# A change to a kernel

A Trainium2 kernel in Tile for eight cores. Each change is traced through the code before it is run; then its result is given, and at the end why.

## The inputs

From the reference program:

~~~python
kernel_name = 'mk_macaron_d1_jaxref_r8_867f2d'
_drawn_inputs = setup_float32
def setup_float32(seed: int=0):
    np.random.seed(seed)
    _w = jnp.asarray
    def _L0_attn_setup():
        import jax, jax.numpy as jnp
        import numpy as np
        B, L, D = (2, 256, 128)
        H, HD = (16, 64)
        LD = 32
        key = jax.random.key(0)
        ks = jax.random.split(key, 6)
        s = lambda fan_in: 1.0 / np.sqrt(fan_in)
        x_bld = jax.random.normal(ks[0], (B, L, D), dtype=jnp.float32)
        Wq = jax.random.normal(ks[1], (D, H, HD), dtype=jnp.float32) * s(D)
        Wkv_down = jax.random.normal(ks[2], (D, LD), dtype=jnp.float32) * s(D)
        Wk_up = jax.random.normal(ks[3], (LD, H, HD), dtype=jnp.float32) * s(LD)
        Wv_up = jax.random.normal(ks[4], (LD, H, HD), dtype=jnp.float32) * s(LD)
        Wout = jax.random.normal(ks[5], (H, HD, D), dtype=jnp.float32) * s(H * HD)
        return {'x_bld': x_bld, 'Wq': Wq, 'Wkv_down': Wkv_down, 'Wk_up': Wk_up, 'Wv_up': Wv_up, 'Wout': Wout}
    _L0_attn_in = _L0_attn_setup()
    def _L0_ffn_setup():
        import jax, jax.numpy as jnp
        import numpy as np
        INT4_QMAX = 7.0
        def simulate_quantize_int4(w):
            scale = jnp.max(jnp.abs(w)) / INT4_QMAX
            q = jnp.clip(jnp.round(w / scale), -8.0, 7.0)
            return q * scale
        key = jax.random.key(0)
        k_x, k_w, k_bias, k_a, k_b = jax.random.split(key, 5)
        d_in, features, rank = (128, 128, 16)
        x = jax.random.normal(k_x, (4, 1024, d_in), dtype=jnp.float32)
        kernel = jax.random.normal(k_w, (d_in, features), dtype=jnp.float32)
        bias = jax.random.normal(k_bias, (features,), dtype=jnp.float32)
        a = jax.random.normal(k_a, (d_in, rank), dtype=jnp.float32) * (1.0 / np.sqrt(d_in))
        b = jax.random.normal(k_b, (rank, features), dtype=jnp.float32) * 0.01
        return {'x': x, 'kernel': kernel, 'bias': bias, 'a': a, 'b': b}
    _L0_ffn_in = _L0_ffn_setup()
    _d = {'L0_attn_x_bld': _L0_attn_in['x_bld'], 'L0_attn_Wq': _L0_attn_in['Wq'], 'L0_attn_Wkv_down': _L0_attn_in['Wkv_down'], 'L0_attn_Wk_up': _L0_attn_in['Wk_up'], 'L0_attn_Wv_up': _L0_attn_in['Wv_up'], 'L0_attn_Wout': _L0_attn_in['Wout'], 'L0_ffn_kernel': _L0_ffn_in['kernel'], 'L0_ffn_bias': _L0_ffn_in['bias'], 'L0_ffn_a': _L0_ffn_in['a'], 'L0_ffn_b': _L0_ffn_in['b']}
    _x0 = _d['L0_attn_x_bld']
    _d['L0_attn_x_bld'] = jax.random.normal(jax.random.fold_in(jax.random.key(0), 1), (16, 512, 128), dtype=_x0.dtype)
    del _x0
    return _d
def setup_float32(seed=0):
    import zlib
    import numpy as np
    out = dict(_drawn_inputs(seed))
    spreads = {}
    factors = {'L0_ffn_a': 8.0, 'L0_ffn_b': 8.0}
    for name, (base, spread) in spreads.items():
        noise = np.random.default_rng([zlib.crc32(name.encode()), seed]).standard_normal(out[name].shape)
        drawn = base * np.exp(spread * noise) if base else spread * noise
        out[name] = jnp.asarray(drawn.astype(out[name].dtype))
    for name, factor in factors.items():
        out[name] = (out[name] * factor).astype(out[name].dtype)
    return out
def setup_inputs():
    return {k: jnp.asarray(v).astype(jnp.bfloat16) for k, v in setup_float32(0).items()}
~~~

## The kernel

This version passes the check below.

~~~python
import concourse.bass as bass
from concourse import mybir
from concourse.libnrt import PhysicalAddress, get_dma_mask_from_physical, logical_to_physical_core_id
BF = mybir.dt.bfloat16
F32 = mybir.dt.float32
ALU = mybir.AluOpType
ACTF = mybir.ActivationFunctionType
AX = mybir.AxisListType
NT = 8
MAGIC = 12582912.0
R7 = 0.14285714924335479736328125
def input_shard_spec():
    return {"L0_attn_x_bld": (("core_a", "core_b", "hbm"), None, None)}
def kernel(tc, ins, outs):
    nc = tc.nc
    out = outs[0]
    x = ins["L0_attn_x_bld"]
    Wq, Wkv = ins["L0_attn_Wq"], ins["L0_attn_Wkv_down"]
    Wk, Wv, Wo = ins["L0_attn_Wk_up"], ins["L0_attn_Wv_up"], ins["L0_attn_Wout"]
    kern, bias, la, lb = ins["L0_ffn_kernel"], ins["L0_ffn_bias"], ins["L0_ffn_a"], ins["L0_ffn_b"]
    V, S, G, PE = nc.vector, nc.scalar, nc.gpsimd, nc.tensor
    with tc.sbuf_pool(name="cst", bufs=1) as cst, \
         tc.sbuf_pool(name="wk", bufs=5) as wk, \
         tc.sbuf_pool(name="pp", bufs=6) as pp, \
         tc.sbuf_pool(name="fb", bufs=2) as fb, \
         tc.psum_pool(name="ps", bufs=2) as ps, \
         tc.psum_pool(name="py", bufs=2) as py, \
         tc.psum_pool(name="pm", bufs=2) as pm:
        def m_tile(shape, dt, name):
            return pm.tile(shape, dt, name=name, tag="m")
        x_sb = cst.tile([128, NT, 128], BF, name="x_sb")
        xv = x.rearrange("b (t p) d -> p (b t) d", p=128)
        kern_sb = cst.tile([128, 128], BF, name="kern_sb")
        wq_sb = cst.tile([128, 8, 128], BF, name="wq_sb")
        wk_sb = cst.tile([32, 8, 128], BF, name="wk_sb")
        a_sb = cst.tile([128, 16], BF, name="a_sb")
        b_sb = cst.tile([16, 128], BF, name="b_sb")
        wkv_sb = cst.tile([128, 32], BF, name="wkv_sb")
        bias_bc = cst.tile([128, 128], BF, name="bias_bc")
        wv_sb = cst.tile([32, 8, 128], BF, name="wv_sb")
        wo_sb = cst.tile([128, 8, 128], BF, name="wo_sb")
        nc.sync.dma_start(out=kern_sb[:], in_=kern[:, :])
        S.dma_start(out=x_sb[:, 0:4, :], in_=xv[:, 0:4, :])
        nc.sync.dma_start(out=a_sb[:], in_=la[:, :])
        S.dma_start(out=wk_sb[:], in_=Wk.rearrange("c (p two) k -> c p (two k)", two=2))
        S.preload_act_table_set("natural_log_exp_and_others")
        nc.sync.dma_start(out=b_sb[:], in_=lb[:, :])
        nc.sync.dma_start(out=wq_sb[:], in_=Wq.rearrange("d (p two) k -> d p (two k)", two=2))
        nc.sync.dma_start(out=wkv_sb[:], in_=Wkv[:, :])
        nc.sync.dma_start(out=bias_bc[:], in_=bias.rearrange("(o f) -> o f", o=1).to_broadcast((128, 128)))
        nc.sync.dma_start(out=x_sb[:, 4:8, :], in_=xv[:, 4:8, :])
        nc.sync.dma_start(out=wv_sb[:], in_=Wv.rearrange("c (p two) k -> c p (two k)", two=2))
        nc.sync.dma_start(out=wo_sb[:], in_=Wo.rearrange("(p two) k o -> (two k) p o", two=2))
        ones = cst.tile([128, 128], BF, name="ones")
        ident = cst.tile([128, 128], BF, name="ident")
        cen = cst.tile([128, 128], BF, name="cen")
        wkT = cst.tile([128, 8, 2, 32], BF, name="wkT")
        wkvZ = cst.tile([128, 640], BF, name="wkvZ")
        eps = cst.tile([128, 1], F32, name="eps")
        mhalf = cst.tile([128, 4], F32, name="mhalf")
        v1 = cst.tile([128, NT, 33], BF, name="v1")
        wvT = cst.tile([128, 8, 128], BF, name="wvT")
        recv = cst.tile([128, 8, NT, 128], BF, name="recv")
        warm = cst.tile([128, 512], BF, name="warm")
        recvx = cst.tile([128, 8, NT, 128], BF, name="recvx")
        recvf = cst.tile([1, 8, 1], F32, name="recvf")
        flag = cst.tile([1, 1], F32, name="flag")
        V.memset(warm[:], 0.0)
        V.memset(ones[:], 1.0)
        G.memset(cen[:], -1.0 / 128)
        G.affine_select(out=ident[:], in_=ones[:], pattern=[[-1, 128]], base=0, channel_multiplier=1,
                        compare_op=ALU.is_equal, fill=0.0)
        G.affine_select(out=cen[:], in_=cen[:], pattern=[[-1, 128]], base=0, channel_multiplier=1,
                        compare_op=ALU.not_equal, fill=127.0 / 128)
        V.memset(wkT[:], 0.0)
        V.memset(wkvZ[:], 0.0)
        V.memset(eps[:], 1e-5)
        V.memset(v1[:], 1.0)
        V.memset(mhalf[:], -0.5)
        G.memset(wvT[:], 0.0)
        G.memset(recv[:, :, 7, :], 0.0)
        x1 = cst.tile([128, NT, 128], BF, name="x1")
        xpb = cst.tile([128, NT, 128], F32, name="xpb")
        x1nT = cst.tile([128, NT, 128], BF, name="x1nT")
        xT = cst.tile([128, NT, 128], BF, name="xT")
        latZ = cst.tile([128, NT, 4, 128], BF, name="latZ")
        lat4 = cst.tile([128, NT, 128], BF, name="lat4")
        wkv4 = cst.tile([128, 4, 32], BF, name="wkv4")
        V.memset(latZ[:, 2:4, :, :], 0.0)
        G.memset(latZ[:, 4:8, :, :], 0.0)
        qT = cst.tile([128, 2, 4, 512], BF, name="qT")
        r_all = cst.tile([128, NT, 16], F32, name="r_all")
        weff = cst.tile([128, 128], BF, name="weff")
        wc = cst.tile([128, 128], BF, name="wc")
        hb = cst.tile([128, 128], BF, name="hb")
        wqk = cst.tile([128, 4, 128], BF, name="wqk")
        wvo = cst.tile([128, 4, 128], BF, name="wvo")
        yn_all = cst.tile([128, NT, 4, 4, 32], BF, name="yn_all")
        osb = cst.tile([128, NT, 128], BF, name="osb")
        def small(n):
            return cst.tile([128, 1], F32, name=n)
        def warm_up(n, cols=512):
            for _ in range(n):
                pz = py.tile([128, 512], F32, name="pz", tag="y")
                PE.matmul(pz[:, 0:cols], warm[:, 0:128], warm[:, 0:cols], start=True, stop=True)
        def stats(src, n, mv):
            st = wk.tile([128, 4, 6], F32, name="st")
            for i in range(n):
                V.bn_stats(out=st[:, i, :], in_=src[:, i, :])
            for i in range(n):
                V.bn_aggr(out=mv[:, i, :], in_=st[:, i, :])
        def rstd(mv, n, on_act):
            ve = wk.tile([128, 4], F32, name="ve")
            rs = wk.tile([128, 4], F32, name="rs")
            if on_act:
                S.activation(ve[:, 0:n], mv[:, 0:n, 1], ACTF.Ln, bias=eps[:])
                S.activation(rs[:, 0:n], ve[:, 0:n], ACTF.Exp, scale=-0.5)
            else:
                G.tensor_scalar(out=ve[:, 0:n], in0=mv[:, 0:n, 1], scalar1=1e-5, scalar2=None, op0=ALU.add)
                G.tensor_tensor(out=rs[:, 0:n], in0=ve[:, 0:n], in1=mhalf[:, 0:n], op=ALU.pow)
            return rs
        def new_mv():
            return wk.tile([128, 4, 2], F32, name="mv")
        def norm(src, mv, rs, i, dst):
            V.tensor_scalar(out=dst, in0=src, scalar1=mv[:, i, 0:1], scalar2=rs[:, i:i + 1],
                            op0=ALU.subtract, op1=ALU.mult)
        def ffn_psum(t, w, xt):
            pf = m_tile([128, 128], F32, "pf")
            PE.matmul(pf[:], xt, w[:], start=True, stop=True)
            return pf
        def put_x1(t, pf, rs):
            V.scalar_tensor_tensor(out=x1[:, t, :], in0=pf[:], scalar=rs, in1=xpb[:, t, :], op0=ALU.mult, op1=ALU.add)
        def q_half(t, h):
            pq = m_tile([128, 2, 128], F32, "pq")
            for i in range(2):
                PE.matmul(pq[:, i, :], wqk[:, 2 * h + i, :], x1nT[:, t, :], start=True, stop=True, skip_group_check=True)
            return pq
        def lat_half(t, h, pool=None):
            pl = m_tile([128, 2, 128], F32, "pl") if pool is None else pool.tile([128, 2, 128], F32, name="pl", tag="y")
            for i in range(2):
                j = 2 * h + i
                PE.matmul(pl[:, i, :], wkvZ[:, j * 128:j * 128 + 128], x1nT[:, t, :], start=True, stop=True,
                          skip_group_check=True)
            return pl
        def v_proj(t):
            pvv = m_tile([128, 32], F32, "pvv")
            PE.matmul(pvv[:], x1nT[:, t, :], wkv_sb[:], start=True, stop=True)
            V.tensor_copy(v1[:, t, 0:32], pvv[:])
        def q_cols(t):
            return qT[:, t // 4, :, (t % 4) * 128:(t % 4) * 128 + 128]
        def bias_add(t0, n):
            G.tensor_tensor(out=xpb[:, t0:t0 + n, :], in0=x_sb[:, t0:t0 + n, :],
                            in1=hb[:].unsqueeze(1).to_broadcast((128, n, 128)), op=ALU.add)
        def front1(t0):
            yield 1, 0.55
            ts = slice(t0, t0 + 2)
            c0 = (t0 - 4) * 128
            pf = m_tile([128, 2, 128], F32, "pf2")
            for i in range(2):
                PE.matmul(pf[:, i, :], xT[:, t0 + i, :], wc[:], start=(i == 0), stop=(i == 1), skip_group_check=True)
            for i in range(2):
                put_x1(t0 + i, pf[:, i, :], state["rs4"][:, t0 - 4 + i:t0 - 3 + i])
            if t0 == 6:
                state["x1"] = cc.remote_dma_broadcast_einops(recvx[:], x1[:], remote_sem=cc.sems[5],
                                                             repeat="R p t c -> S p R t c")
            yield 1, 0.6
            mv = new_mv()
            stats(x1[:, ts, :], 2, mv)
            rs = rstd(mv, 2, False)
            yield 3, 0.45
            xn = wk.tile([128, 2, 128], BF, name="xn4")
            for i in range(2):
                norm(x1[:, t0 + i, :], mv, rs, i, xn[:, i, :])
            yield 2, 0.2
            pt2 = m_tile([128, 2, 128], BF, "pt2")
            for i in range(2):
                PE.transpose(pt2[:, i, :], xn[:, i, :], ident[:])
            V.tensor_copy(x1nT[:, ts, :], pt2[:])
            yield 1, 0.33
            xf = x1nT[:, ts, :].rearrange("p t c -> p (t c)")
            pl = m_tile([128, 2, 128], F32, "pl4")
            PE.matmul(pl[:], wkv4[:].rearrange("p r c -> p (r c)"), xf, start=True, stop=True)
            V.tensor_copy(lat4[:, ts, :], pl[:])
            for j in range(4):
                nc.sync.dma_start(out=latZ[32 * j:32 * j + 32, ts, j, :], in_=lat4[32 * j:32 * j + 32, ts, :])
            for g in range(4):
                yield (1 if g % 2 == 0 else 0), 0.33
                pq = m_tile([128, 256], F32, "pq4")
                PE.matmul(pq[:], wqk[:, g, :], xf, start=True, stop=True)
                V.tensor_copy(qT[:, 1, g, c0:c0 + 256], pq[:])
            yield 1, 0.13
            pvv = m_tile([128, 2, 32], F32, "pvv4")
            for i in range(2):
                PE.matmul(pvv[:, i, :], x1nT[:, t0 + i, :], wkv_sb[:], start=(i == 0), stop=(i == 1), skip_group_check=True)
            V.tensor_copy(v1[:, ts, 0:32], pvv[:])
        def tail(ts):
            n, t0, last = len(ts), ts[0], ts[-1] == NT - 1
            ynT = wk.tile([128, 2, 4, 128], BF, name="ynT")
            for k, t in enumerate(ts):
                yield (2 if k == 0 else 1), 0.33
                pt = m_tile([128, 4, 128], BF, "pty")
                for g in range(4):
                    PE.transpose(pt[:, g, :], yn_all[:, t, g, :, :].rearrange("p a c -> p (a c)"), ident[:])
                V.tensor_copy(ynT[:, k, :, :], pt[:])
            yield 1, 0.35 + 0.28 * n
            po = m_tile([128, 2, 128], F32, "pox")
            for k, t in enumerate(ts):
                for g in range(4):
                    PE.matmul(po[:, k, :], ynT[:, k, g, :], wvo[:, g, :], start=(g == 0), stop=(g == 3),
                              skip_group_check=True)
            x2 = wk.tile([128, 2, 128], BF, name="x2")
            V.tensor_tensor(out=x2[:, 0:n, :], in0=po[:, 0:n, :], in1=x1[:, t0:t0 + n, :], op=ALU.add)
            mv = new_mv()
            stats(x2, n, mv)
            rs = rstd(mv, n, last)
            x2b = wk.tile([128, 2, 128], F32, name="x2b")
            hbb = hb[:].unsqueeze(1).to_broadcast((128, n, 128))
            if not last:
                G.tensor_tensor(out=x2b[:, 0:n, :], in0=x2[:, 0:n, :], in1=hbb, op=ALU.add)
            yield 1, 0.2
            pt3 = m_tile([128, 2, 128], BF, "pt3")
            for k in range(n):
                PE.transpose(pt3[:, k, :], x2[:, k, :], ident[:])
            xT3 = wk.tile([128, 2, 128], BF, name="xT3")
            V.tensor_copy(xT3[:, 0:n, :], pt3[:, 0:n, :])
            if last:
                V.tensor_tensor(out=x2b[:, 0:n, :], in0=x2[:, 0:n, :], in1=hbb, op=ALU.add)
            yield 2, 0.27 * n
            pf = m_tile([128, 2, 128], F32, "pf3")
            for k in range(n):
                PE.matmul(pf[:, k, :], xT3[:, k, :], wc[:], start=True, stop=True, skip_group_check=True)
            for k, t in enumerate(ts):
                V.scalar_tensor_tensor(out=osb[:, t, :], in0=pf[:, k, :], scalar=rs[:, k:k + 1], in1=x2b[:, k, :],
                                       op0=ALU.mult, op1=ALU.add)
            if last:
                return
            inc = cc.remote_dma_broadcast_einops(recv[:, :, t0:t0 + n, :], osb[:, t0:t0 + n, :],
                                                 remote_sem=cc.sems[t0 // 2], repeat="R p t c -> S p R t c")
            yield 3, 0.0
            cc.wait_inc(cc.sems[t0 // 2], inc, acquire=[recv[:, :, t0:t0 + n, :]])
            for t in ts:
                nc.sync.dma_start(out=ov[:, :, t, :], in_=recv[:, :, t, :])
        chunks = []
        for t in range(NT):
            for jp in range(2):
                kbs = [t % 4] + list(range(t % 4))
                for i, kb in enumerate(kbs):
                    chunks.append((t // 4, t % 4, jp, kb, i == 0, i == len(kbs) - 1))
        state = {}
        def emit_S(c):
            b, qt, jp, kb, first, last = c
            s = ps.tile([128, 2, 4, 128], F32, name="s")
            for jj in range(2):
                PE.matmul(s[:, jj, :, :], latZ[:, b * 4 + kb, jp * 2 + jj, :],
                          qT[:, b, :, qt * 128:qt * 128 + 128], start=True, stop=True)
            p = pp.tile([128, 2, 4, 128], BF, name="p")
            S.activation(p[:], s[:], ACTF.Exp, scale=0.125)
            if kb == qt:
                G.affine_select(out=p[:], in_=p[:], pattern=[[0, 8], [1, 128]], base=0, channel_multiplier=-1,
                                compare_op=ALU.is_ge, fill=0.0)
            return p
        def emit_AV(c, p):
            b, qt, jp, kb, first, last = c
            t = b * 4 + qt
            if first:
                state["y", t, jp] = py.tile([128, 4, 2, 33], F32, name="y")
            y, yn = state["y", t, jp], yn_all[:, t, :, :, :]
            for g in range(4):
                for jj in range(2):
                    PE.matmul(y[:, g, jj, :], p[:, jj, g, :], v1[:, b * 4 + kb, :],
                              start=first and g == 0 and jj == 0, stop=last and g == 3 and jj == 1,
                              skip_group_check=True)
            if last:
                rr = r_all[:, t, jp * 8:jp * 8 + 8].rearrange("p (g j) -> p g j", g=4)
                V.reciprocal(rr, y[:, :, :, 32])
                V.tensor_tensor(out=yn[:, :, jp * 2:jp * 2 + 2, :], in0=y[:, :, :, 0:32],
                                in1=rr.unsqueeze(3).to_broadcast((128, 4, 2, 32)), op=ALU.mult)
                if jp == 1:
                    if t in (1, 3, 5):
                        tasks.append(Task(tail((t - 1, t)), None))
                    elif t >= 6:
                        tasks.append(Task(tail((t,)), None))
        tasks = []
        clock = [0]
        class Task:
            def __init__(self, gen, tile, after=None):
                self.gen, self.tile, self.after, self.done, self.step = gen, tile, after, False, 0
                gap, self.cost = next(gen)
                self.ready = clock[0] + gap - 1
            def run(self):
                nxt = next(self.gen, None)
                self.step += 1
                if nxt is None:
                    self.done = True
                    tasks.remove(self)
                else:
                    self.ready, self.cost = clock[0] + nxt[0], nxt[1]
        def run_tasks(budget):
            left = 2
            for t in list(tasks):
                while (left and not t.done and t.ready <= clock[0] and (left == 2 or t.cost <= budget + 0.05)
                       and (t.after is None or t.after())):
                    budget -= t.cost
                    left -= 1
                    t.run()
        def need(t):
            for k in list(tasks):
                if k.tile is not None and k.tile <= t:
                    while not k.done:
                        k.run()
        ov = out.rearrange("(r b) (t p) d -> p r (b t) d", r=8, p=128)
        with tc.collective(replica_groups=[list(range(8))], shared_outs=[recv[:], recvx[:], recvf[:]], sems=7) as cc:
          with tc.manual_schedule(engines={mybir.EngineType.PE, mybir.EngineType.Activation, mybir.EngineType.DVE,
                                           mybir.EngineType.SP, mybir.EngineType.Pool}):
            amax = cst.tile([128, 1], BF, name="amax")
            warm_up(4)
            warm_up(1, 256)
            V.tensor_reduce(out=amax[:], in_=kern_sb[:], axis=AX.X, op=ALU.max, apply_absolute_value=True)
            pa = m_tile([1, 128], BF, "pa")
            PE.transpose(pa[:], amax[:], ident[:])
            gmax = cst.tile([1, 1], BF, name="gmax")
            V.tensor_reduce(out=gmax[:], in_=pa[:], axis=AX.X, op=ALU.max)
            warm_up(1)
            pg = m_tile([128, 1], F32, "pg")
            PE.matmul(pg[:], ones[0:1, :], gmax[:], start=True, stop=True)
            pat = m_tile([16, 128], BF, "pat")
            PE.transpose(pat[:], a_sb[:], ident[:])
            aT = cst.tile([16, 128], BF, name="aT")
            S.mul(aT[:], pat[:], 0.5)
            pk = ps.tile([128, 8, 32], BF, name="pk", tag="s")
            for i in range(8):
                PE.transpose(pk[:, i, :], wk_sb[:, i, :], ident[0:32, 0:32])
            S.copy(wkT[0:64, :, 0, :], pk[0:64, :, :])
            S.copy(wkT[64:128, :, 1, :], pk[64:128, :, :])
            ptx = m_tile([128, 3, 128], BF, "ptx3")
            for i in range(1, 4):
                PE.transpose(ptx[:, i - 1, :], x_sb[:, i, :], ident[:])
            warm_up(2, 256)
            rg, gm, s0, e0, e1, scale = small("rg"), small("gm"), small("s0"), small("e0"), small("e1"), small("scale")
            rinv, d0, d1, nd, hs = small("rinv"), small("d0"), small("d1"), small("nd"), small("hs")
            q0 = cst.tile([128, 128], F32, name="q0")
            q1 = cst.tile([128, 128], F32, name="q1")
            V.tensor_copy(gm[:], pg[:])
            V.reciprocal(rg[:], pg[:])
            V.tensor_scalar(out=s0[:], in0=gm[:], scalar1=R7, scalar2=None, op0=ALU.mult)
            V.tensor_scalar(out=rinv[:], in0=rg[:], scalar1=7.0, scalar2=None, op0=ALU.mult)
            V.scalar_tensor_tensor(out=e0[:], in0=s0[:], scalar=-8.0, in1=gm[:], op0=ALU.mult, op1=ALU.add)
            V.tensor_scalar(out=q0[:], in0=kern_sb[:], scalar1=rinv[:], scalar2=384.0, op0=ALU.mult, op1=ALU.add)
            V.tensor_tensor(out=e1[:], in0=e0[:], in1=s0[:], op=ALU.add)
            mv0 = new_mv()
            stats(x_sb[:, 0:1, :], 1, mv0)
            rs0 = rstd(mv0, 1, True)
            S.mul(hb[:], bias_bc[:], 0.5)
            xn0 = cst.tile([128, 128], BF, name="xn0")
            G.tensor_scalar(out=xn0[:], in0=x_sb[:, 0, :], scalar1=mv0[:, 0, 0:1], scalar2=rs0[:, 0:1],
                            op0=ALU.subtract, op1=ALU.mult)
            bias_add(0, 1)
            bias_add(1, 3)
            S.copy(xT[:, 1:4, :], ptx[:])
            wqT = cst.tile([128, 8, 128], BF, name="wqT")
            for half in range(2):
                pt = ps.tile([128, 4, 128], BF, name="ptq", tag="s")
                for i in range(4):
                    PE.transpose(pt[:, i, :], wq_sb[:, half * 4 + i, :], ident[:])
                S.copy(wqT[:, half * 4:half * 4 + 4, :], pt[:])
            V.scalar_tensor_tensor(out=scale[:], in0=e1[:], scalar=R7, in1=s0[:], op0=ALU.mult, op1=ALU.add)
            V.tensor_scalar(out=q0[:], in0=q0[:], scalar1=-384.0, scalar2=None, op0=ALU.add)
            V.scalar_tensor_tensor(out=d0[:], in0=scale[:], scalar=-8.0, in1=gm[:], op0=ALU.mult, op1=ALU.add)
            V.tensor_scalar(out=hs[:], in0=scale[:], scalar1=0.5, scalar2=None, op0=ALU.mult)
            V.tensor_tensor(out=d1[:], in0=d0[:], in1=scale[:], op=ALU.add)
            V.tensor_tensor(out=nd[:], in0=d1[:], in1=rg[:], op=ALU.mult)
            V.scalar_tensor_tensor(out=q1[:], in0=q0[:], scalar=nd[:], in1=q0[:], op0=ALU.mult, op1=ALU.add)
            warm_up(1, 256)
            pt0 = m_tile([128, 128], BF, "pt0")
            PE.transpose(pt0[:], xn0[:], ident[:])
            S.copy(xT[:, 0, :], pt0[:])
            pab = m_tile([128, 128], F32, "pab")
            PE.matmul(pab[:], aT[:], b_sb[:], start=True, stop=True)
            V.tensor_scalar(out=q1[:], in0=q1[:], scalar1=MAGIC, scalar2=-MAGIC, op0=ALU.add, op1=ALU.add)
            V.tensor_scalar(out=q1[:], in0=q1[:], scalar1=-8.0, scalar2=7.0, op0=ALU.max, op1=ALU.min)
            pw = ps.tile([128, 8, 64], F32, name="pw", tag="s")
            for i in range(8):
                PE.matmul(pw[:, i, :], wqT[:, i, :], wkT[:, i, :, :], start=(i == 0), stop=(i == 7), skip_group_check=True)
            S.copy(wqk[:], pw[:].rearrange("p (g i) c -> p g (i c)", g=4))
            V.scalar_tensor_tensor(out=weff[:], in0=q1[:], scalar=hs[:], in1=pab[:], op0=ALU.mult, op1=ALU.add)
            warm_up(2, 128)
            pf0 = ffn_psum(0, weff, xT[:, 0, :])
            pc = m_tile([128, 128], F32, "pc")
            PE.matmul(pc[:], cen[:], weff[:], start=True, stop=True)
            warm_up(3, 256)
            S.copy(wc[:], pc[:])
            mv1 = new_mv()
            st1 = wk.tile([128, 4, 6], F32, name="st")
            V.bn_stats(out=st1[:, 0, :], in_=x_sb[:, 1, :])
            V.bn_stats(out=st1[:, 1, :], in_=x_sb[:, 2, :])
            V.tensor_tensor(out=x1[:, 0, :], in0=pf0[:], in1=xpb[:, 0, :], op=ALU.add)
            V.bn_stats(out=st1[:, 2, :], in_=x_sb[:, 3, :])
            mva = new_mv()
            st2 = wk.tile([128, 4, 6], F32, name="st")
            V.bn_stats(out=st2[:, 0, :], in_=x1[:, 0, :])
            V.bn_aggr(out=mv1[:, 0, :], in_=st1[:, 0, :])
            V.bn_aggr(out=mva[:, 0, :], in_=st2[:, 0, :])
            V.bn_aggr(out=mv1[:, 1, :], in_=st1[:, 1, :])
            V.bn_aggr(out=mv1[:, 2, :], in_=st1[:, 2, :])
            mv4 = cst.tile([128, 4, 2], F32, name="mv4")
            st4 = cst.tile([128, 4, 6], F32, name="st4")
            rsa = rstd(mva, 1, True)
            rs1 = rstd(mv1, 3, True)
            pf = py.tile([128, 3, 128], F32, name="pf123", tag="y")
            for i in range(3):
                PE.matmul(pf[:, i, :], xT[:, 1 + i, :], wc[:], start=(i == 0), stop=(i == 2), skip_group_check=True)
            ptx4 = ps.tile([128, 4, 128], BF, name="ptx4", tag="s")
            for i in range(4):
                PE.transpose(ptx4[:, i, :], x_sb[:, 4 + i, :], ident[:])
            warm_up(3, 256)
            V.tensor_copy(wkvZ[:].rearrange("p (r z) -> p r z", z=160)[:, :, 0:32],
                          wkv_sb[:].unsqueeze(1).to_broadcast((128, 4, 32)))
            V.tensor_copy(wkv4[:], wkv_sb[:].unsqueeze(1).to_broadcast((128, 4, 32)))
            V.bn_stats(out=st4[:, 0, :], in_=x_sb[:, 4, :])
            xn2 = cst.tile([128, 4, 128], BF, name="xn2")
            norm(x1[:, 0, :], mva, rsa, 0, xn2[:, 0, :])
            V.bn_stats(out=st4[:, 1, :], in_=x_sb[:, 5, :])
            put_x1(1, pf[:, 0, :], rs1[:, 0:1])
            mvb = new_mv()
            stats(x1[:, 1:2, :], 1, mvb)
            V.bn_stats(out=st4[:, 2, :], in_=x_sb[:, 6, :])
            pt2 = m_tile([128, 128], BF, "pt2")
            PE.transpose(pt2[:], xn2[:, 0, :], ident[:])
            warm_up(2, 256)
            S.copy(x1nT[:, 0, :], pt2[:])
            S.copy(xT[:, 4:8, :], ptx4[:])
            put_x1(2, pf[:, 1, :], rs1[:, 1:2])
            pqs = [m_tile([128, 2, 128], F32, "pqs") for _ in range(2)]
            for g in range(4):
                PE.matmul(pqs[g // 2][:, g % 2, :], wqk[:, g, :], x1nT[:, 0, :],
                          start=(g % 2 == 0), stop=(g % 2 == 1), skip_group_check=True)
            pls = [ps.tile([128, 2, 128], F32, name="pls", tag="s") for _ in range(2)]
            for j in range(4):
                PE.matmul(pls[j // 2][:, j % 2, :], wkvZ[:, j * 128:j * 128 + 128], x1nT[:, 0, :],
                          start=(j % 2 == 0), stop=(j % 2 == 1), skip_group_check=True)
            warm_up(3, 256)
            S.copy(q_cols(0)[:, 0:2, :], pqs[0][:])
            V.tensor_copy(q_cols(0)[:, 2:4, :], pqs[1][:])
            S.copy(latZ[:, 0, 0:2, :], pls[0][:])
            V.tensor_copy(latZ[:, 0, 2:4, :], pls[1][:])
            rsb = rstd(mvb, 1, True)
            mv2 = new_mv()
            stats(x1[:, 2:3, :], 1, mv2)
            rs2 = rstd(mv2, 1, False)
            norm(x1[:, 1, :], mvb, rsb, 0, xn2[:, 1, :])
            p_0 = emit_S(chunks[0])
            p_1 = emit_S(chunks[1])
            pt2 = py.tile([128, 128], BF, name="pt2b", tag="y")
            PE.transpose(pt2[:], xn2[:, 1, :], ident[:])
            put_x1(3, pf[:, 2, :], rs1[:, 2:3])
            mvc = new_mv()
            stc = wk.tile([128, 4, 6], F32, name="st")
            V.bn_stats(out=stc[:, 0, :], in_=x1[:, 3, :])
            V.tensor_copy(x1nT[:, 1, :], pt2[:])
            V.bn_aggr(out=mvc[:, 0, :], in_=stc[:, 0, :])
            norm(x1[:, 2, :], mv2, rs2, 0, xn2[:, 2, :])
            pqh = [q_half(1, h) for h in range(2)]
            pls = [lat_half(1, h, py) for h in range(2)]
            for h in range(2):
                V.tensor_copy(q_cols(1)[:, 2 * h:2 * h + 2, :], pqh[h][:])
            S.copy(latZ[:, 1, 0:2, :], pls[0][:])
            pt2 = m_tile([128, 128], BF, "pt2")
            PE.transpose(pt2[:], xn2[:, 2, :], ident[:])
            V.tensor_copy(latZ[:, 1, 2:4, :], pls[1][:])
            V.tensor_copy(x1nT[:, 2, :], pt2[:])
            rsc = rstd(mvc, 1, True)
            def make_wvo():
                yield 1, 0.4
                pv = m_tile([128, 8, 32], BF, "pv")
                for i in range(8):
                    PE.transpose(pv[:, i, :], wv_sb[:, i, :], ident[0:32, 0:32])
                for par in range(2):
                    for hh in range(2):
                        V.tensor_copy(wvT[hh * 64:hh * 64 + 64, par::2, par * 64 + hh * 32:par * 64 + hh * 32 + 32],
                                      pv[hh * 64:hh * 64 + 64, par::2, :])
                for h in range(2):
                    yield 1, 0.33
                    po = m_tile([128, 2, 128], F32, "po")
                    for i in range(4):
                        PE.matmul(po[:, i // 2, :], wvT[:, 4 * h + i, :], wo_sb[:, 4 * h + i, :], start=(i == 0),
                                  stop=(i == 3), skip_group_check=True)
                    V.tensor_copy(wvo[:, 2 * h:2 * h + 2, :], po[:])
            def front0(t):
                if t == 3:
                    yield 1, 0.22
                    norm(x1[:, t, :], mvc, rsc, 0, xn2[:, t, :])
                    yield 1, 0.13
                    pt2 = m_tile([128, 128], BF, "pt2")
                    PE.transpose(pt2[:], xn2[:, t, :], ident[:])
                    V.tensor_copy(x1nT[:, t, :], pt2[:])
                else:
                    yield 1, 0.2
                pl = m_tile([128, 128], F32, "pl3")
                PE.matmul(pl[:], wkv4[:].rearrange("p r c -> p (r c)"), x1nT[:, t, :], start=True, stop=True)
                V.tensor_copy(lat4[:, t, :], pl[:])
                for j in range(4):
                    nc.sync.dma_start(out=latZ[32 * j:32 * j + 32, t, j, :], in_=lat4[32 * j:32 * j + 32, t, :])
                for h in range(2):
                    yield 1 - h, 0.33
                    V.tensor_copy(q_cols(t)[:, 2 * h:2 * h + 2, :], q_half(t, h)[:])
                yield 1, 0.1
                v_proj(t)
            clock[0] = 2
            f3 = Task(front0(3), 3, lambda: clock[0] > 3)
            f4 = Task(front1(4), 4, lambda: clock[0] > 5)
            f6 = Task(front1(6), 6, lambda: f4.step > 1)
            fw = Task(make_wvo(), None, lambda: f6.step > 1)
            tasks[:0] = [Task(front0(2), 2), f3, f4, f6, fw]
            pend = [(chunks[0], p_0), (chunks[1], p_1)]
            LAG = 3
            for i, c in enumerate(chunks):
                if i < 2:
                    continue
                clock[0] = i
                need(c[0] * 4 + c[1])
                p = emit_S(c)
                pend.append((c, p))
                budget = 1.0
                if i == 2:
                    v_proj(0)
                    v_proj(1)
                if i == 3:
                    V.bn_stats(out=st4[:, 3, :], in_=x_sb[:, 7, :])
                    for k in range(4):
                        V.bn_aggr(out=mv4[:, k, :], in_=st4[:, k, :])
                    state["rs4"] = rstd(mv4, 4, False)
                if i == 4:
                    bias_add(4, 2)
                if i == 7:
                    bias_add(6, 2)
                if len(pend) > LAG:
                    if pend[0][0][5]:
                        budget -= 0.45
                    emit_AV(*pend.pop(0))
                run_tasks(budget)
            while pend:
                clock[0] += 1
                emit_AV(*pend.pop(0))
                run_tasks(1.0)
            ok = cst.tile([128, NT, 16], F32, name="ok")
            okb = cst.tile([128, 128], BF, name="okb")
            G.tensor_scalar(out=ok[:], in0=r_all[:], scalar1=1e-20, scalar2=1e20, op0=ALU.max, op1=ALU.min)
            def check_rows():
                yield 2, 0.2
                V.tensor_tensor(out=okb[:], in0=ok[:].rearrange("p t h -> p (t h)"),
                                in1=r_all[:].rearrange("p t h -> p (t h)"), op=ALU.is_equal)
                yield 1, 0.2
                pn = m_tile([1, 128], F32, "pn")
                PE.matmul(pn[:], ones[:, 0:1], okb[:], start=True, stop=True)
                low = cst.tile([1, 1], F32, name="low")
                V.tensor_reduce(out=low[:], in_=pn[:], axis=AX.X, op=ALU.min)
                V.tensor_scalar(out=flag[:], in0=low[:], scalar1=127.5, scalar2=None, op0=ALU.is_lt)
                state["f"] = cc.remote_dma_broadcast_einops(recvf[:], flag[:], remote_sem=cc.sems[6],
                                                            repeat="R p c -> S p R c")
            tasks.append(Task(check_rows(), None))
            while tasks:
                clock[0] += 1
                run_tasks(1.0)
            for arm in tc.SwitchCoreId([mybir.EngineType.Pool], n=128):
                  rank = arm.logical % 8
                  root = logical_to_physical_core_id(arm.logical - rank, trn_type="TRN2")
                  me = arm.pa.phys
                  if rank:
                      pa = PhysicalAddress.from_phys(root)
                      cc.remote_dma(recv[:, rank, 7, :], osb[:, 7, :], remote_sem=cc.sems[4], pid=pa.pnc,
                                    routing_id=pa.rid, dma_engine_mask=get_dma_mask_from_physical(me, root))
                  else:
                      total = sum(bin(get_dma_mask_from_physical(
                          logical_to_physical_core_id(arm.logical + r, trn_type="TRN2"), me)).count("1")
                          for r in range(1, 8))
                      cc.wait_inc(cc.sems[4], total, acquire=[recv[:, 1:8, 7, :]])
            cc.wait_inc(cc.sems[5], state["x1"], acquire=[recvx[:]])
            cc.wait_inc(cc.sems[6], state["f"], acquire=[recvf[:]])
            nc.sync.dma_start(out=ov[:, 0, 7, :], in_=osb[:, 7, :])
            nc.sync.dma_start(out=ov[:, 1:8, 7, :], in_=recv[:, 1:8, 7, :])
            anyf = cst.tile([1, 1], mybir.dt.int32, name="anyf")
            V.tensor_reduce(out=anyf[:], in_=recvf[:], axis=AX.XY, op=ALU.max)
        def safe_attention():
            xv1 = recvx[:].rearrange("p r (b t) d -> p (r b) t d", b=2)
            fv = out.rearrange("b (t p) d -> p b t d", p=128)
            with tc.For_i(0, 16, 1) as bi:
                xb = fb.tile([128, 4, 128], BF, name="xb")
                V.tensor_copy(xb[:].unsqueeze(1), xv1[:, bass.ds(bi, 1), :, :])
                mv = new_mv()
                stats(xb, 4, mv)
                rs = rstd(mv, 4, False)
                fo = fb.tile([128, 4, 128], BF, name="fo")
                for t in range(4):
                    xn = fb.tile([128, 128], BF, name="xn")
                    norm(xb[:, t, :], mv, rs, t, xn[:])
                    pt = m_tile([128, 128], BF, "ptn")
                    PE.transpose(pt[:], xn[:], ident[:])
                    V.tensor_copy(x1nT[:, t, :], pt[:])
                    for h in range(2):
                        V.tensor_copy(q_cols(t)[:, 2 * h:2 * h + 2, :], q_half(t, h)[:])
                        V.tensor_copy(latZ[:, t, 2 * h:2 * h + 2, :], lat_half(t, h)[:])
                    v_proj(t)
                for t in range(4):
                    for h in range(16):
                        g, j = h // 4, h % 4
                        sp = ps.tile([128, 4, 128], F32, name="sp", tag="s")
                        PE.matmul(sp[:], q_cols(t)[:, g, :], latZ[:, 0:4, j, :], start=True, stop=True)
                        sc = fb.tile([128, 512], F32, name="sc")
                        S.mul(sc[:], sp[:].rearrange("p k c -> p (k c)"), 0.125)
                        G.affine_select(out=sc[:], in_=sc[:], pattern=[[-1, 512]], base=128 * t, channel_multiplier=1,
                                        compare_op=ALU.is_ge, fill=-3.3895313892515355e38)
                        nm = fb.tile([128, 1], F32, name="nm")
                        V.tensor_reduce(out=nm[:], in_=sc[:], axis=AX.X, op=ALU.max, negate=True)
                        pr = fb.tile([128, 4, 128], BF, name="pr")
                        S.activation(pr[:].rearrange("p k c -> p (k c)"), sc[:], ACTF.Exp, bias=nm[:])
                        pt = m_tile([128, 4, 128], BF, "ptp")
                        for k in range(4):
                            PE.transpose(pt[:, k, :], pr[:, k, :], ident[:])
                        prT = fb.tile([128, 4, 128], BF, name="prT")
                        V.tensor_copy(prT[:], pt[:])
                        yp = py.tile([128, 33], F32, name="yp", tag="y")
                        for k in range(4):
                            PE.matmul(yp[:], prT[:, k, :], v1[:, k, :], start=(k == 0), stop=(k == 3))
                        rd = fb.tile([128, 1], F32, name="rd")
                        V.reciprocal(rd[:], yp[:, 32:33])
                        V.tensor_scalar(out=yn_all[:, t, g, j, :], in0=yp[:, 0:32], scalar1=rd[:], scalar2=None, op0=ALU.mult)
                    pt = m_tile([128, 4, 128], BF, "pty")
                    for g in range(4):
                        PE.transpose(pt[:, g, :], yn_all[:, t, g, :, :].rearrange("p a c -> p (a c)"), ident[:])
                    ynT = fb.tile([128, 4, 128], BF, name="ynTf")
                    V.tensor_copy(ynT[:], pt[:])
                    po = m_tile([128, 128], F32, "pof")
                    for g in range(4):
                        PE.matmul(po[:], ynT[:, g, :], wvo[:, g, :], start=(g == 0), stop=(g == 3))
                    x2 = fb.tile([128, 1, 128], BF, name="x2f")
                    V.tensor_tensor(out=x2[:, 0, :], in0=po[:], in1=xb[:, t, :], op=ALU.add)
                    mv2 = new_mv()
                    stats(x2, 1, mv2)
                    rs2 = rstd(mv2, 1, False)
                    x2b = fb.tile([128, 128], F32, name="x2bf")
                    G.tensor_tensor(out=x2b[:], in0=x2[:, 0, :], in1=hb[:], op=ALU.add)
                    pt3 = m_tile([128, 128], BF, "pt3f")
                    PE.transpose(pt3[:], x2[:, 0, :], ident[:])
                    xT3 = fb.tile([128, 128], BF, name="xT3f")
                    V.tensor_copy(xT3[:], pt3[:])
                    pf = m_tile([128, 128], F32, "pff")
                    PE.matmul(pf[:], xT3[:], wc[:], start=True, stop=True)
                    V.scalar_tensor_tensor(out=fo[:, t, :], in0=pf[:], scalar=rs2[:, 0:1], in1=x2b[:], op0=ALU.mult, op1=ALU.add)
                nc.sync.dma_start(out=fv[:, bass.ds(bi, 1), :, :], in_=fo[:].unsqueeze(1))
        fr = nc.values_load(anyf[:], min_val=0, max_val=1)
        with tc.If(fr > 0):
            safe_attention()
~~~

## The check

Each version is built for the chip and then run in the instruction-level simulator with its race detector on. The run must end, and the outputs must be finite and agree with the reference within bounds. A version can fail by a data race, a semaphore race, a deadlock, NaN or inf, wrong values, a read of memory that it has not written, or a refusal by the build. The simulator fills memory that was never written with NaN and refuses most reads of bytes that still belong to an earlier tile. Tile gives a tile its slot at its first write; tiles of one tag take their slots in the order in which the code first writes them, while other ready work may be reordered; a deadlock over slots is found when the kernel is built.

## Change 1, to the kernel above

~~~diff
--- before.py
+++ after.py
@@ -479,7 +479,7 @@
                         V.tensor_copy(wvT[hh * 64:hh * 64 + 64, par::2, par * 64 + hh * 32:par * 64 + hh * 32 + 32],
                                       pv[hh * 64:hh * 64 + 64, par::2, :])
                 for h in range(2):
-                    yield 1, 0.33
+                    yield 3 - h, 0.33
                     po = m_tile([128, 2, 128], F32, "po")
                     for i in range(4):
                         PE.matmul(po[:, i // 2, :], wvT[:, 4 * h + i, :], wo_sb[:, 4 * h + i, :], start=(i == 0),
@@ -510,8 +510,10 @@
             f4 = Task(front1(4), 4, lambda: clock[0] > 5)
             f6 = Task(front1(6), 6, lambda: f4.step > 1)
             fw = Task(make_wvo(), None, lambda: f6.step > 1)
-            tasks[:0] = [Task(front0(2), 2), f3, f4, f6, fw]
+            f2 = Task(front0(2), 2)
+            tasks[:0] = [f2, f3, f4, f6, fw]
             pend = [(chunks[0], p_0), (chunks[1], p_1)]
+            f2.run()
             LAG = 3
             for i, c in enumerate(chunks):
                 if i < 2:
~~~

### Trace

1. Hunk 1, in `make_wvo`: the gap yielded before each `wvo` half becomes `yield 3 - h`, so 3 and then 2 instead of 1 and 1. It moves the "po" tiles (tag "m") and the two writes `V.tensor_copy(wvo[:, 2 * h:2 * h + 2, :], po[:])`.
 Hunk 2: `front0(2)` gets the name `f2`, and `f2.run()` executes its first step before the chunk loop. It touches "pl3" (tag "m"), `lat4[:, 2]` and the four DMAs into `latZ[:, 2]`.

2. Does the early `f2.run()` read anything unwritten? It uses `wkv4` and `x1nT[:, 2, :]`. Both have a `V.tensor_copy` above, the latter just before `rsc`. `latZ[:, 2:4]` was zeroed by `V.memset(latZ[:, 2:4, :, :], 0.0)`, and Tile orders the DMAs after that. These reads are covered.

3. Tag "m" has two slots. Before "pl3" come the two "pq" tiles and "pt2", all of whose copies are written earlier. "pl3" therefore waits only on earlier instructions, and the two "pvv" tiles follow it. No slot cycle arises.

4. Effect on the clock: `clock[0] = 2`, so `f2.run()` sets `ready = 2 + 1 = 3`. In the old order this step ran at i=2 and also left ready 3. At i=2 nothing else can run: f3 needs clock > 3, f4 needs clock > 5, and f6 and fw need steps of others. From i=3 on, `f2` matches the old schedule.

5. Who guarantees that `wvo` is written before `tail` reads it? `fw = Task(make_wvo(), None, ...)` has tile None, so `need` skips it. `tail` has no `after`. Only list order, gaps and costs separate them, so the loop has to be run by hand. Chunks: t=0 is 0-1, t=1 is 2-5, t=2 is 6-11, t=3 is 12-19; the AV popped at i is chunk i-3. The budget is 1.0, or 0.55 when that chunk is last.

6. Trips (two steps at most; the first is free of the cost test):
 - i=3 (0.55): f2 run 2. i=4 (0.55): f2, f3. i=5 (1.0): f2 ends, f3. i=6 (0.55): f3; f4 at 0.55 does not fit.
 - i=7 (1.0): f3 0.33, f4 0.55 (step 1, ready 8, cost 0.6).
 - i=8 (0.55): chunk 5 ends t=1 and appends `tail((0, 1))` with ready 9; f3 ends; f4 does not fit.
 - i=9 (1.0): f4 0.6 (step 2, ready 12); f6 0.55 exceeds 0.45; tail 0.33 runs its first transposes.
 - i=10 (1.0): f6 0.55 (step 1); tail 0.33 runs its second transposes and yields `1, 0.35 + 0.28 * n`, that is ready 11, cost 0.91.
 - i=11 (0.55): f6 0.6 is first (step 2, ready 14); left budget -0.05, so neither fw (0.4) nor tail fits.
 - i=12 (1.0): f4 0.45 (ready 14); fw 0.4 fits 0.60 and runs its `wvT` step. Both steps are used.

7. Here the gap decides. Old: fw ready 13. New: `yield 3 - h` with h=0 gives ready 12 + 3 = 15.

8. i=13: chunk 10 is not last, budget 1.0. f4 and f6 are ready at 14, fw at 15, so none runs. The tail has ready 11 and `left == 2`, which waives the cost of 0.91. It runs `PE.matmul(po[:, k, :], ynT[:, k, g, :], wvo[:, g, :], ...)`. With the old gap, fw took that first step at i=13, leaving 0.67, under which 0.91 did not fit; its second half came at i=14 (f4 0.2, then 0.33 within 0.40).

9. Could another line have written `wvo` by then? The two copies in `make_wvo` are its only writers, and neither has been issued. Dependencies follow the order in which code is written, so the matmul gets no wait on the later copies. All four g blocks are unwritten bytes.

10. Later writes of `wvo` only follow that read, so tiles 0 and 1 cannot be repaired. The early `f2` step is harmless. The fault is fixed at trace time and certain on every schedule: a read of a never-written tile, met before any NaN it would carry into `x2`. The forecast is failure by an unwritten read.

Verdict before the run: it reads memory that it has not written, or goes out of bounds (chance of passing: 3 in 100).

### Result

The version read memory that it had not written, or went out of bounds.

~~~text
concourse.bass_interp.WorkerFailure: Worker process crashed during simulation: 1 (exit code 1), 2 (exit code 1), 3 (exit code 1), 4 (exit code 1), 5 (exit code 1), 6 (exit code 1), 7 (exit code 1), 8 (exit code 1)
Worker 1 raised RuntimeError: Attempt to read data for sbuf tensor wvo_180 (id: 43) accessed memory that's uninitialized
(The other workers' errors are in this exception's `raised`, and on stderr.)
~~~

## Trying a fix

Steps 5, 8 and 9 already found this fault. The message's `wvo_180` is tile `wvo`, which every worker's tail matmul reads before its copies. Hunk 1's gap exposed it; the repair must make all tails wait for `fw`, so both `Task(tail(...))` lines take that condition.

~~~diff
--- before.py
+++ after.py
@@ -278,7 +278,7 @@
                 if jp == 1:
                     if t in (1, 3, 5):
-                        tasks.append(Task(tail((t - 1, t)), None))
+                        tasks.append(Task(tail((t - 1, t)), None, lambda: fw.done))
                     elif t >= 6:
-                        tasks.append(Task(tail((t,)), None))
+                        tasks.append(Task(tail((t,)), None, lambda: fw.done))
         tasks = []
         clock = [0]
~~~

`fw` precedes every tail in the list, so its trips do not depend on them: it should run its halves at i=19 and i=22, and `tail((0, 1))` starts at i=23, behind both copies. `fw` never waits for a tail, so the loop ends. Later tails bunch together, but five `ynT` tiles fit five slots and every "m" tile is consumed within its step. A slot or remote ordering fault hidden so far is the small remaining risk. Chance of passing: 91 in 100.

The patched version passed the check.

The patch cures the fault: `fw.done` is true only after both `wvo` copies are traced. The run confirms the pass, not i=19, i=22 or i=23, and the patched version was not run on a chip. "must make all tails wait" is false: only `tail((0, 1))` needs it here, and its transposes never read `wvo`. The patch holds them back as well; a gate before "pox" would suffice. The second edit was not tested alone.

## Why change 1 failed

Tile orders accesses as they are traced, so a read traced before its producer gets no wait for it. `tail((0, 1))` has no `after`: list order, gaps and costs alone kept it behind `fw` in the passing kernel.

A chip would be harmed by the same program: stale bytes would enter the output of tiles 0 and 1, and `flag`, computed from `r_all`, would not trigger the fallback.

The trace in hindsight. The forecast was right. Steps 6 to 8 decided it; their budgets, ready times and costs recount correctly, including f6 at 0.6 in i=11 and the tail at 0.91 in i=13. Step 7's new ready time of 15 is the deciding number. The result settles step 9: the simulator reports `wvo` as uninitialized. It does not print the reading instruction, but `wvo` is read only by the matmuls in `tail` and in `safe_attention`, and the latter is traced after both copies, so the reader is the matmul in `tail`. That `f2.run()` is harmless, as steps 2 to 4 argue, is borne out by the patched version, which keeps that call and `yield 3 - h`.

To carry over. When a change alters gaps, costs or list order in a cooperative task list whose tasks share a buffer without an explicit gate, replay the budgets to see whether the consumer's step is still traced after every producer's step, counting any rule that waives a cost.
